# A change to a kernel

A Trainium2 kernel in raw Bass. Each change is traced through the code before it is run; then its result is given, and at the end why.

## The inputs

From the reference program:

~~~python
kernel_name = 'mk_pixart_resid_d1_seqx_r4_2f8f26'
~~~

The reference program's inputs, by name, type and shape:

~~~text
x: float32 [2, 1024, 256]
ctx_1024: float32 [2, 154, 256]
condB_tau: float32 [2]
fside_BxS2_0: float32 [2, 154]
L0_xcond_Wq: float32 [256, 256]
L0_xcond_bq: float32 [256]
L0_xcond_Wk: float32 [256, 256]
L0_xcond_bk: float32 [256]
L0_xcond_Wv: float32 [256, 256]
L0_xcond_bv: float32 [256]
L0_xcond_Wo: float32 [256, 256]
L0_xcond_bo: float32 [256]
L0_ffn_router_w: float32 [256, 8]
L0_ffn_router_b: float32 [8]
L0_ffn_w1: float32 [8, 256, 2048]
L0_ffn_b1: float32 [8, 2048]
L0_ffn_w2: float32 [8, 1024, 256]
L0_ffn_b2: float32 [8, 256]
~~~

## The kernel

This version passes the check below. Parts that the changes do not touch are left out, as marked.

~~~python
from contextlib import ExitStack
import numpy as np
import concourse.bass as bass
from concourse import mybir
ALU = mybir.AluOpType
ACT = mybir.ActivationFunctionType
AX_X = mybir.AxisListType.X
F32 = mybir.dt.float32
BF16 = mybir.dt.bfloat16
I32 = mybir.dt.int32
U32 = mybir.dt.uint32
P = 128
BATCH, SEQ, DIM = 2, 1024, 256
# ... lines 14 to 18 left out
EXPERTS, HIDDEN = 8, 1024
# ... lines 20 to 22 left out
TILES = TOKENS // P
# ... lines 24 to 26 left out
TPC = CHUNK // P
KD = DIM // P
GROUPS = HEADS // 4
PIECE = 32
PIECES = P // PIECE
WHOLE_TILES = 13
MIXED_TILES = 5
SLOT_TILES = WHOLE_TILES + MIXED_TILES
MIXED_AT = (3, 6, 9, 12, 15)
WHOLE_SLOTS = P * WHOLE_TILES
MIXED_PIECES = MIXED_TILES * PIECES
QUARTERS = 4
HQ = HIDDEN // QUARTERS
KH = HQ // P
# ... lines 41 to 47 left out
HEADS_PER_BANK = BANK // CTX
# ... lines 49 to 52 left out
EXPERT_W = KD * 2 * HQ + KH * DIM
# ... lines 54 to 60 left out
Q_AT = {1: (-1, 2), 2: (-1, 11), 3: (0, 9)}
TURN_X, PROJECT_0, PROJECT_1, LESS_HIGH_0, LESS_HIGH_1, LESS_MID_0, LESS_MID_1 = 0, 2, 4, 5, 6, 8, 9
HALF = HEADS // KD
PAIRS = len(Q_PARTS)
PROBS = 6
# ... lines 66 to 74 stand in the diff
ARGMAX_AT = {0: (CHUNKS_LAST, 2), 1: (CHUNKS_LAST, 6)}
RANK_AT = {0: (CHUNKS_LAST, 3), 1: (CHUNKS_LAST, 7)}
PLACE_AT = {0: (CHUNKS_LAST, 4), 1: (CHUNKS_LAST, 8)}
def constants():
    p = np.arange(P)
    parts = {
# ... lines 81 to 87 left out
        "slot_start": np.tile(P * np.arange(WHOLE_TILES), (P, 1)),
        "piece_start": np.tile(PIECE * np.arange(MIXED_PIECES), (P, 1)),
        "piece_back": np.tile((PIECE * (np.arange(MIXED_PIECES)[None, :] - np.arange(PIECES)[:, None])).reshape(1, -1), (P, 1)),
        "piece_lane": np.tile(PIECE * np.arange(PIECES), (P, 1)),
        "mixed_slot": P * np.arange(MIXED_TILES)[None, :] + p[:, None],
# ... lines 93 to 99 left out
    at, spans = 0, {}
# ... lines 101 to 106 left out
def build(nc, x, ctx_t, tau, delta, wq, bq, wk, bk, wv, bv, wo, bo, rw, rb, weights, b1, b2, const, ones, minus_ones, out,
# ... lines 108 to 110 left out
    with ctx:
        def sb(name, shape, dt=F32, stack=ctx):
            return stack.enter_context(nc.sbuf_tensor(name, shape, dt))
        def bank(name):
            return ctx.enter_context(nc.psum_tensor(name, [P, BANK], F32))
        def sem(name):
            return ctx.enter_context(nc.semaphore(name))
        consts = sb("consts", [P, CONSTANTS.shape[1]])
        slot_row = sb("slot_row", [P, 2, SLOT_TILES], U32)
        bias_row = sb("bias_row", [P, QUARTERS, MIXED_TILES], U32)
        tile_expert = sb("tile_expert", [1, WHOLE_TILES + MIXED_PIECES], I32)
# ... lines 122 to 127 left out
        b1_sb = sb("b1_sb", [P, QUARTERS * EXPERTS, HIDDEN_BLOCKS])
        b1_of = sb("b1_of", [P, WHOLE_TILES, QUARTERS, HIDDEN_BLOCKS])
        sb("first_experts", [P, EARLY_EXPERTS * EXPERT_W], stack=early)
# ... lines 131 to 190 left out
        before = sb("before", [P, CHUNKS, EXPERTS], BF16, early)
        chunk_count = sb("chunk_count", [P, EXPERTS], stack=early)
        place = sb("place", [P, TPC, EXPERTS], stack=early)
# ... lines 194 to 216 left out
        room_to_slot = sb("room_to_slot", [P, WHOLE_TILES], stack=early)
        lane_used = sb("lane_used", [P, PIECES], stack=early)
        lane_to_piece = sb("lane_to_piece", [P, PIECES, MIXED_PIECES], stack=early)
        unused = sb("unused", [P, SLOT_TILES], stack=early)
        spare = sb("spare", [P, 2, SLOT_TILES], stack=early)
        whole_ended = sb("whole_ended", [1, WHOLE_TILES, EXPERTS], stack=early)
        piece_ended = sb("piece_ended", [1, MIXED_PIECES, EXPERTS], stack=early)
        expert_f = sb("expert_f", [1, WHOLE_TILES + MIXED_PIECES], stack=early)
        mixed_ended = sb("mixed_ended", [P, MIXED_TILES, EXPERTS], stack=early)
        mixed_expert = sb("mixed_expert", [P, MIXED_TILES], stack=early)
# ... lines 227 to 240 stand in the diff
        piece_w1 = sb("piece_w1", [P, PIECES, KD * 2 * HQ])
        piece_w2 = sb("piece_w2", [P, PIECES, KH * DIM])
        b1_rows = nc.dram_tensor("b1_rows", (QUARTERS * EXPERTS, 2 * HQ), F32).ap()
        banks = [bank(f"bank{n}") for n in range(8)]
        score_ps, st_ps, o_ps, work_ps = banks[0:2], banks[2:4], banks[4:6], banks[6:8]
        h_ps, y_ps, xin_ps = banks[0:3], banks[3:6], banks[6:8]
# ... lines 247 to 257 left out
        s_b2 = sem("s_b2")
        b1_stored = sem("b1_stored")
        b1_turned = sem("b1_turned")
        b1_copied = sem("b1_copied")
        s_quarter = [sem(f"s_quarter{q}") for q in range(QUARTERS)]
# ... lines 263 to 271 left out
        gathered = [sem(f"gathered{n}") for n in range(GATHERS)]
# ... lines 273 to 338 left out
        rooms_done = sem("rooms_done")
        info_ready = sem("info_ready")
        routed = sem("routed")
        tables_done = sem("tables_done")
# ... lines 343 to 349 stand in the diff
        u_ready = sem("u_ready")
        w1_moved = sem("w1_moved")
        y_ready = sem("y_ready")
        y_added = sem("y_added")
        mixed_ready = sem("mixed_ready")
        w1_copied = sem("w1_copied")
# ... lines 356 to 364 stand in the diff
            return (c + 2) % 3
        def route_due(c, i, table):
            return [chunk for chunk, at in table.items() if (c, i) == at]
        def out_ps(t):
            n = t % TPC if t >= TILES - TPC else 0
            return (work_ps, score_ps, st_ps, o_ps)[n]
        def mixed(n):
            return n % SLOT_TILES in MIXED_AT
        def mixed_count(n):
            q, j = divmod(n, SLOT_TILES)
            return MIXED_TILES * q + sum(at <= j for at in MIXED_AT)
        def whole_count(n):
            return n + 1 - mixed_count(n)
        def tile_at(n):
            j = n % SLOT_TILES
            return WHOLE_TILES + MIXED_AT.index(j) if mixed(j) else whole_count(j) - 1
        def last_mixed(n):
            return max((i for i in range(n) if mixed(i)), default=None)
        def mixed_at(m):
            return m // MIXED_TILES * SLOT_TILES + MIXED_AT[m % MIXED_TILES]
        def whole_at(w):
            return [i for i in range(QUARTERS * SLOT_TILES) if not mixed(i)][w]
        def next_mixed(n):
            i = next((i for i in range(n + 1, QUARTERS * SLOT_TILES) if mixed(i)), None)
            back = -1 if last_mixed(n + 1) is None else last_mixed(n + 1)
            return (None, 0, 0) if mixed(n) or i is None else (i, n - back - 1, i - back - 1)
        def downs(n):
            first = [last_mixed(n)] if mixed(n) and last_mixed(n) is not None else []
            return first, [n - 2] if n >= 2 and not mixed(n - 2) else []
        steps_all = QUARTERS * SLOT_TILES
        down_order = sum((sum(downs(n), []) for n in range(steps_all)), [])
# ... lines 396 to 418 stand in the diff
            else:
                engine.wait_ge(u_ready, whole_count(n))
        STEPS = SCORE_BANKS * TPC
        SCHEDULE = [(c, i) for c in range(-1, CHUNKS) for i in range(STEPS)] + [(CHUNKS, 0), (CHUNKS, 1)]
        def due(c, i, step):
            chunk, n = divmod(STEPS * (c - 1) + i - step, STEPS)
# ... lines 425 to 427 left out
        def unit_due(c, i, lag):
            chunk, unit = divmod(STEPS * c + i - UNIT_AT - lag, STEPS)
# ... lines 430 to 434 left out
        def q_ps(c):
            return o_ps if c == 2 else work_ps
        def max_due(c, i):
            return [(c - at[0], m) for m, at in enumerate(MAX_AT) if i == at[1] and 0 <= c - at[0] < CHUNKS]
        def stack_at(h):
            return KD * (h % HALF) + h // HALF
        def score_step(i):
            bank_of, t = divmod(i, TPC)
            m, n = divmod(bank_of, HALF_BANKS)
            first = HEADS_PER_BANK * n
            return t, m, first, min(HEADS_PER_BANK, HALF - first)
# ... lines 446 to 448 left out
        def _(sp):
# ... lines 450 to 462 left out
            def load_first_q(m):
                for n, part in enumerate(Q_PARTS):
                    if part == 0:
                        continue
                    if n == Q_PARTS.index(1):
                        sp.wait_ge(first_mid, m + 1)
                    if n == Q_PARTS.index(2):
                        sp.wait_ge(first_low, m + 1)
                    sp.dma_start(q_rows(0, n)[:, m::KD, :], q_split[:, 0, m, part, :]).then_inc(first_q_loaded[m], 16)
            def load_q(c):
                if c >= 3:
                    sp.wait_ge(st_ready, UNITS * (c - 2))
                for n, part in enumerate(Q_PARTS):
                    if n == 0:
                        sp.wait_ge(q_high, KD * (c + 1))
                    if n == Q_PARTS.index(1):
                        sp.wait_ge(q_mid, KD * c)
                    if n == Q_PARTS.index(2):
                        sp.wait_ge(q_low, KD * c)
                    sp.dma_start(q_rows(c, n), q_split[:, c % 2, :, part, :]).then_inc(q_loaded[c], 16)
            def load_k(b):
                sp.wait_ge(k_split_done, b + 1)
                for n, part in enumerate(K_PARTS):
# ... lines 486 to 492 left out
            def load_experts(q, first, last):
                for e in range(first, last):
                    sp.dma_start(w_sb[:, (q % 2) * EXPERTS + e, :], weights[q, :, e, :]).then_inc(s_quarter[q], 16)
# ... lines 496 to 538 left out
            sp.dma_start(b2_sb[:, :, :].rearrange("p e n -> p (e n)"),
                         b2.rearrange("(o n) -> o n", o=1).to_broadcast([P, EXPERTS * DIM])).then_inc(s_b2, 16)
            sp.wait_ge(b1_copied, 1)
            sp.dma_start(b1_rows.rearrange("e (m n) -> (e m) n", n=P), b1_t[:, :]).then_inc(b1_stored, 16)
            for e in range(EXPERTS):
                sp.wait_ge(xin_ready, 2 * e + 2)
                load_experts(1, e, e + 1)
            for q in range(2, QUARTERS):
                sp.wait_ge(y_ready, SLOT_TILES * (q - 1))
                load_experts(q, 0, EXPERTS)
        @block.gpsimd
        def _(pool):
            pool.memset(row_buf[:, 0, :], 0.0).then_inc(pool_ready, 1)
            pool.memset(minus_half[:, :], -0.5).then_inc(pool_ready, 1)
            pool.memset(k_stack[0:STACK, :, :, CTX:CTX_PAD], 0.0).then_inc(pool_ready, 1)
            pool.memset(v_main[:, :, :, :], 0.0).then_inc(pool_ready, 1)
            pool.memset(v_rest[:, :, :, :, :], 0.0).then_inc(pool_ready, 1)
            def power(var, rstd, mv, t0, n, signal):
                pool.tensor_scalar(var[:, t0:t0 + n], mv[:, t0:t0 + n, 1], EPS, None, ALU.add).then_inc(pool_step, 1)
                count[0] += 1
                pool.wait_ge(pool_step, count[0])
                pool.tensor_tensor(rstd[:, t0:t0 + n], var[:, t0:t0 + n], minus_half[:, 0:n],
                                   ALU.pow).then_inc(signal, 1)
            count = [0]
# ... lines 563 to 567 left out
            def add_bo(c):
# ... lines 569 to 572 left out
                pool.tensor_tensor(at, at, bo_sb[:, :].rearrange("p (o n) -> p o n", o=1).to_broadcast([P, TPC, DIM]),
                                   ALU.add).then_inc(x_biased, 1)
# ... lines 575 to 594 left out
            for b in range(BATCH):
                pool.wait_ge(v_copied, b + 1)
                pool.tensor_tensor(v_main[:, b, :, 0:HDIM], v_tmp[:, b, 0, :].rearrange("p (h d) -> p h d", d=HDIM),
                                   bv_sb[:, :].rearrange("p (h d) -> p h d", d=HDIM), ALU.add).then_inc(v_done, 1)
                pool.tensor_tensor(v_tmp[:, b, 1, :], v_tmp[:, b, 1, :], bv_sb[:, :], ALU.add).then_inc(v_biased, 1)
# ... lines 600 to 641 left out
                                   const_of("token_number")[:, t:t + 1], ALU.is_equal, ALU.mult).then_inc(last_hots, 1)
            pool.wait_ge(routed, 1)
            pool.wait_ge(zeros_stored, 16)
            for n in range(TPC):
                pool.wait_ge(rows_stored[n], 16 * CHUNKS)
# ... lines 647 to 712 stand in the diff
                        left.remove(i - last_quarter)
            for j in left:
                store_out(j)
            pool.wait_ge(s_out, 16 * SLOT_TILES)
        @block.tensor
        def _(pe):
            def keep_busy(n, ps):
                for _ in range(n):
                    pe.matmul(ps[:, :], warm[:, 0:P], warm[:, :], start=True, stop=True)
            pe.wait_ge(warm_ready, 1)
            keep_busy(WARM_UPS, st_ps[0])
# ... lines 724 to 752 left out
            def scores(c, i):
# ... lines 754 to 771 left out
                t, m, first, heads = score_step(i)
                if c == 0 and i >= BUSY_FROM:
                    keep_busy(1, score_bank(c, i))
                for n in range(heads):
                    at = KD * (first + n) + m
# ... lines 777 to 816 left out
            def values_rest(c, g):
# ... lines 818 to 823 left out
                pe.matmul(o_ps[group % 2][:, :], v_rest[:, c // 2, g, :, :].rearrange("p j n -> p (j n)"),
                          probs[:, UNITS_PER_GROUP * group % PROBS, :], start=True, stop=False,
                          skip_group_check=True).then_inc(pv_done, 1)
            def values(c, g):
# ... lines 828 to 830 left out
                for j in range(4):
                    pe.matmul(o_ps[group % 2][32 * j:32 * j + 32, :], v_main[:, c // 2, 4 * g + j, :],
                              probs[:, (n + j) % PROBS, :], start=False, stop=True,
                              skip_group_check=True).then_inc(pv_done, 1)
            def rank(c, ps):
# ... lines 836 to 853 left out
                for t in range(TPC - 1):
                    pe.matmul(ranks[:, EXPERTS * (t + 1):].rearrange("p (t e) -> p t e", e=EXPERTS), ones_b[:, :],
                              all_tiles(onehot_b[:, TPC * c + t, :], TPC - 1 - t), start=False, stop=False)
                pe.matmul(ranks.rearrange("p (t e) -> p t e", e=EXPERTS), ones_b[:, :], all_tiles(before[:, c, :], TPC),
# ... lines 858 to 863 stand in the diff
                        pe.wait_ge(last_hots, t - (TILES - TPC) + 1)
                    ins = pe.matmul(ps[:, 0:P], room_hot[:, t, :], token_at[:, t, :], start=(t == first), stop=(t == last - 1))
                ins.then_inc(signal, 1)
            def turn_o(t):
# ... lines 868 to 871 left out
                elif t > 0 and c < CHUNKS - 1:
# ... lines 873 to 882 left out
            def turn_on(t):
# ... lines 884 to 886 left out
                elif t % TPC >= 2 and t < TILES - TPC:
# ... lines 888 to 915 left out
            def route(t):
# ... lines 917 to 919 left out
                elif t < TILES - TPC:
# ... lines 921 to 940 left out
            project_k(1, o_ps)
# ... lines 942 to 952 left out
            keep_busy(BUSY_BEFORE_SCORES, score_ps[1])
# ... lines 954 to 979 left out
            keep_busy(BUSY_BEFORE_O, score_ps[1])
# ... lines 981 to 988 left out
            keep_busy(BUSY_BEFORE_FIRST, score_ps[1])
# ... lines 990 to 993 left out
            keep_busy(BUSY_BEFORE_RANK, o_ps[1])
# ... lines 995 to 997 left out
            keep_busy(BUSY_BEFORE_REST, o_ps[1])
            collect(TILES - TPC, TILES, work_ps[1], rest_ready)
            keep_busy(BUSY_BEFORE_ROOMS, o_ps[1])
            pe.wait_ge(rooms_done, 2)
            pe.matmul(st_ps[0][:, 0:WHOLE_TILES], room_tokens[:, :], room_to_slot[:, :], start=True, stop=True)
            for c in range(PIECES):
                for lane in range(PIECES):
                    ins = pe.matmul(st_ps[0][PIECE * c:PIECE * (c + 1), WHOLE_TILES:SLOT_TILES],
                                    room_tokens[:, PIECE * lane:PIECE * (lane + 1)], lane_to_piece[:, lane, c::PIECES],
                                    start=(lane == 0), stop=(lane == PIECES - 1))
            ins.then_inc(info_ready, 1)
            keep_busy(BUSY_BEFORE_FFN, o_ps[1])
            experts = [None] * WHOLE_TILES
            def load_expert(n):
                experts[n] = pe.value_load(tile_expert[0:1, n:n + 1], min_val=0, max_val=EXPERTS - 1)
            def expert_weights(n, first, last):
                which = n // SLOT_TILES % 2 * EXPERTS + experts[tile_at(n)]
                return w_sb[:, bass.ds(which, 1), first:last].rearrange("p o n -> p (o n)")
            def turn_in(j):
                pe.wait_ge(gathered[j % GATHERS], 16 * (j // GATHERS + 1))
                if j >= 2:
                    pe.wait_ge(xin_copied, j - 1)
                if j >= 4 and mixed(j - 4):
                    pe.wait_ge(ut_copied, mixed_count(j - 4))
                for k in range(KD):
                    ins = pe.transpose(xin_ps[j % 2][:, P * k:P * (k + 1)], slot_in[:, j % GATHERS, P * k:P * (k + 1)], ident)
                ins.then_inc(xin_ready, 1)
            def up(n):
                q, j = divmod(n, SLOT_TILES)
                if n >= RING and mixed(n - RING):
                    pe.wait_ge(biased, mixed_count(n - RING))
                elif n >= RING:
                    pe.wait_ge(u_ready, whole_count(n - RING))
# ... lines 1031 to 1042 stand in the diff
                                            slot_xt[:, tile_at(n), k, PIECE * c:PIECE * (c + 1)],
                                            piece_w1[:, c, 2 * HQ * k:2 * HQ * (k + 1)], start=(k == 0), stop=(k == KD - 1))
                else:
                    pe.wait_ge(w1_moved, whole_count(n))
                    for m in range(HIDDEN_BLOCKS):
                        for k in range(KD):
                            ins = pe.matmul(h_ps[j % RING][:, P * m:P * (m + 1)], w1_now[:, whole_count(n) % 2, k, P * m:P * (m + 1)],
                                            slot_xt[:, tile_at(n), k, :], start=(k == 0), stop=(k == KD - 1))
                ins.then_inc(h_ready, 1)
            def turn_u(n):
                pe.wait_ge(mixed_ready, mixed_count(n))
# ... lines 1054 to 1057 left out
                ins.then_inc(ut_ready, 1)
            def down(n):
                d = downs_before(n)
                if d >= RING:
                    pe.wait_ge(y_added, d - RING + 1)
# ... lines 1063 to 1069 stand in the diff
                                            mixed_ut[:, k, PIECE * c:PIECE * (c + 1)],
                                            piece_w2[:, c, DIM * k:DIM * (k + 1)], start=(k == 0), stop=(k == KH - 1))
                else:
                    pe.wait_ge(u_ready, whole_count(n))
                    for k in range(KH):
                        ins = pe.matmul(y_ps[d % RING][:, 0:DIM], act_ut[:, whole_count(n) % RING, k, :],
                                        expert_weights(n, at + DIM * k, at + DIM * (k + 1)), start=(k == 0), stop=(k == KH - 1))
                ins.then_inc(y_ready, 1)
            pe.wait_ge(tables_done, 1)
# ... lines 1079 to 1082 left out
            for n in range(QUARTERS * SLOT_TILES):
                mixed_down, whole_down = downs(n)
# ... lines 1085 to 1093 left out
                if n + 2 < WHOLE_TILES:
                    load_expert(n + 2)
                if n >= 1 and mixed(n - 1):
# ... lines 1097 to 1102 left out
        def _(act):
# ... lines 1104 to 1126 left out
            def load_first_high(m, pairs):
                act.wait_ge(q_high, m + 1)
                for n, part in enumerate(Q_PARTS):
# ... lines 1130 to 1148 left out
            def copy_o(c, g):
# ... lines 1150 to 1153 left out
                act.activation(attn_t[:, c % 2, g, :], o_ps[group % 2][:, :], ACT.Copy).then_inc(o_copied, 1)
# ... lines 1155 to 1214 left out
            def copy_in(j):
                act.wait_ge(xin_ready, j + 1)
                act.activation(slot_xt[:, tile_at(j), :, :].rearrange("p k n -> p (k n)"), xin_ps[j % 2][:, 0:DIM],
                               ACT.Copy).then_inc(xin_copied, 1)
            experts = [None] * (WHOLE_TILES + MIXED_PIECES)
            def load_expert(n):
                experts[n] = act.value_load(tile_expert[0:1, n:n + 1], min_val=0, max_val=EXPERTS - 1)
            def move_w1(n):
                q = n // SLOT_TILES
                act.wait_ge(s_quarter[q], 16 * EXPERTS)
                if q == 0:
                    load_expert(tile_at(n))
                if whole_count(n) > 2:
                    act.wait_ge(h_ready, whole_at(whole_count(n) - 3) + 1)
                act.activation(w1_now[:, whole_count(n) % 2, :, :].rearrange("p k n -> p (k n)"),
                               w_sb[:, bass.ds(q % 2 * EXPERTS + experts[tile_at(n)], 1), 0:KD * 2 * HQ].rearrange("p o n -> p (o n)"),
                               ACT.Copy).then_inc(w1_moved, 1)
            def copy_w1(n, c):
                q = n // SLOT_TILES
                at = WHOLE_TILES + PIECES * (tile_at(n) - WHOLE_TILES) + c
                act.wait_ge(s_quarter[q], 16 * EXPERTS)
                if q == 0:
                    load_expert(at)
                if last_mixed(n) is not None:
                    act.wait_ge(h_ready, last_mixed(n) + 1)
                act.activation(piece_w1[:, c, :], w_sb[:, bass.ds(q % 2 * EXPERTS + experts[at], 1), 0:KD * 2 * HQ].rearrange("p o n -> p (o n)"),
                               ACT.Copy).then_inc(w1_copied, 1)
            def gates(n):
# ... lines 1243 to 1245 left out
                if mixed(n):
                    act.wait_ge(biased, mixed_count(n))
                    act.activation(gate[:, n % 2, :, :], hidden[:, KH:2 * KH, :], ACT.Sigmoid).then_inc(gate_ready, 1)
                else:
                    act.wait_ge(h_ready, n + 1)
                    q = n // SLOT_TILES
                    if q == 0:
                        act.wait_ge(b1_placed, whole_count(n))
                    for m in range(KH):
                        ins = act.activation(gate[:, n % 2, m, :], h_ps[j % RING][:, P * (KH + m):P * (KH + m + 1)], ACT.Sigmoid,
                                             bias=b1_of[:, tile_at(n), q, KH + m:KH + m + 1])
                    ins.then_inc(gate_ready, 1)
            def copy_ut(n):
                act.wait_ge(ut_ready, mixed_count(n))
                if last_mixed(n) is not None:
                    act.wait_ge(y_ready, downs_before(last_mixed(n)) + 1)
                act.activation(mixed_ut[:, :, :].rearrange("p k n -> p (k n)"), xin_ps[n % 2][:, 0:DIM],
                               ACT.Copy).then_inc(ut_copied, 1)
            act.wait_ge(tables_done, 1)
# ... lines 1265 to 1268 left out
            copy_w1(mixed_at(0), 0)
            copy_in(0)
            copy_w1(mixed_at(0), 1)
            copy_in(1)
            for n in range(QUARTERS * SLOT_TILES):
                if 1 <= n and n + 1 < QUARTERS * SLOT_TILES and not mixed(n + 1):
# ... lines 1275 to 1281 stand in the diff
                gates(n)
        @block.vector
        def _(dve):
            count = [0]
            def step(ins):
                ins.then_inc(dve_step, 1)
                count[0] += 1
            def settle():
                dve.wait_ge(dve_step, count[0])
# ... lines 1291 to 1316 left out
            def rest_of_first_q(m):
                dve.wait_ge(q_high, m + 1)
                dve.scalar_tensor_tensor(q_rest[:, m, :], work_ps[m][:, :], bq_sb[:, m:m + 1], q_split[:, 0, m, 0, :],
                                         ALU.add, ALU.subtract).then_inc(q_rest_done, 1)
# ... lines 1321 to 1325 left out
            def scale_k(b, ps):
                for m in range(KD):
                    dve.wait_ge(k_ready, KD * b + m + 1)
                    ins = dve.tensor_scalar(k_full[:, b, m, :], ps[m][:, 0:CTX_PAD], bk_sb[:, m:m + 1], tau_sb[:, b:b + 1],
                                            ALU.add, ALU.mult)
# ... lines 1331 to 1351 left out
            scale_k(1, o_ps)
# ... lines 1353 to 1361 left out
            def maxes(c, i):
                n = STEPS * c + i
                t, m, first, k = score_step(i)
                dve.wait_ge(score_ready, n + 1)
                dve.tensor_reduce(row_max[:, c % 2, m, t, first:first + k],
# ... lines 1367 to 1384 left out
            def residual(t):
# ... lines 1386 to 1392 left out
                dve.tensor_tensor(row_buf[:, t % TPC, DIM:2 * DIM], out_ps(t)[0][:, 0:DIM], x_sb[:, t, :],
                                  ALU.add).then_inc(x2_done, 1)
# ... lines 1395 to 1403 left out
            def logits_of(t):
# ... lines 1405 to 1407 left out
                dve.tensor_tensor(logits[:, t, :], out_ps(t)[0][:, 0:EXPERTS], rb_sb[:, :], ALU.add).then_inc(logits_done, 1)
# ... lines 1409 to 1425 left out
            def count_before(c):
                dve.wait_ge(onehot_done, c)
                step(dve.tensor_reduce(chunk_count[:, :], onehot_b[:, TPC * (c - 1):TPC * c, :].rearrange("p t e -> p e t"),
                                       AX_X, ALU.add))
# ... lines 1430 to 1432 left out
                dve.tensor_tensor(before[:, c, :], before[:, c - 1, :], chunk_count[:, :], ALU.add).then_inc(before_done, 1)
            def place_of(c, ps):
                at = slice(TPC * c, TPC * (c + 1))
                dve.wait_ge(rank_ready, c + 1)
                dve.tensor_tensor(place[:, :, :], ps[:, 0:TPC * EXPERTS].rearrange("p (t e) -> p t e", e=EXPERTS),
                                  onehot_b[:, at, :], ALU.mult).then_inc(rank_read, 1)
                dve.wait_ge(rank_read, c + 1)
                step(dve.tensor_reduce(slot[:, at], place[:, :, :], AX_X, ALU.add))
                settle()
                step(dve.tensor_scalar(room[:, at], slot[:, at], -(P - 1) / 2, ROUND_AT, ALU.add, ALU.add))
# ... lines 1443 to 1492 left out
            step(dve.tensor_scalar(rounded[:, :], totals, (PIECE - 1) / 2, ROUND_PIECE, ALU.add, ALU.add))
# ... lines 1494 to 1496 left out
            step(dve.tensor_scalar(full[:, :], need, -(P - PIECE) / 2, ROUND_AT, ALU.add, ALU.add))
# ... lines 1498 to 1500 left out
            step(dve.scalar_tensor_tensor(nearly[:, :], wanted[:, 0:EXPERTS], float(P - PIECE), need, ALU.add, ALU.is_equal))
# ... lines 1502 to 1504 left out
            step(dve.tensor_tensor_scan(wanted_sum[:, 1:2 * EXPERTS + 1], const_of("one16"), wanted[:, :], 0.0, ALU.mult, ALU.add))
# ... lines 1506 to 1510 left out
            step(dve.tensor_tensor(whole, given[:, 0:EXPERTS], given[:, EXPERTS:2 * EXPERTS], ALU.add))
            settle()
            step(dve.tensor_tensor(short[:, :], need, whole, ALU.subtract))
            step(dve.tensor_tensor_scan(whole_end[:, :], const_of("one16")[:, 0:EXPERTS], whole, 0.0, ALU.mult, ALU.add))
# ... lines 1515 to 1518 left out
            step(dve.tensor_tensor_scan(pieces_end[:, :], const_of("one16")[:, 0:EXPERTS], in_pieces[:, :], 0.0, ALU.mult, ALU.add))
# ... lines 1520 to 1528 left out
            step(dve.tensor_reduce(room_plan[:, :], plan[:, :, :], AX_X, ALU.add))
            settle()
            step(dve.tensor_tensor(room_at[:, :], room_plan[:, :], const_of("within_room"), ALU.add))
# ... lines 1532 to 1540 left out
            dve.scalar_tensor_tensor(lane_to_piece[:, :, :], const_of("piece_back").rearrange("p (l u) -> p l u", l=PIECES),
                                     room_at[:, 2:3],
                                     lane_used[:, :].rearrange("p (l o) -> p l o", o=1).to_broadcast([P, PIECES, MIXED_PIECES]),
# ... lines 1544 to 1548 left out
            step(dve.tensor_tensor(whole_ended[:, :, :], starts(const_of("slot_start"), 1, WHOLE_TILES),
                                   ends(whole_end, 1, WHOLE_TILES), ALU.is_ge))
            step(dve.tensor_tensor(piece_ended[:, :, :], starts(const_of("piece_start"), 1, MIXED_PIECES),
                                   ends(pieces_end, 1, MIXED_PIECES), ALU.is_ge))
            settle()
            step(dve.tensor_reduce(expert_f[:, 0:WHOLE_TILES], whole_ended[:, :, :], AX_X, ALU.add))
            step(dve.tensor_reduce(expert_f[:, WHOLE_TILES:], piece_ended[:, :, :], AX_X, ALU.add))
            settle()
            dve.tensor_scalar(tile_expert[:, :], expert_f[:, :], float(EXPERTS - 1), None, ALU.min).then_inc(tables_done, 1)
            dve.wait_ge(rest_ready, 1)
            dve.wait_ge(first_copied, 1)
            dve.tensor_tensor(room_tokens[:, :], work_ps[1][:, 0:P], first_tokens[:, :], ALU.add).then_inc(rooms_done, 1)
# ... lines 1561 to 1569 left out
            dve.scalar_tensor_tensor(slot_row[:, :, :], both(token_of), -1.0, spare[:, :, :], ALU.add,
                                     ALU.add).then_inc(routed, 1)
            step(dve.tensor_tensor(mixed_ended[:, :, :], starts(const_of("mixed_slot"), P, MIXED_TILES),
                                   ends(pieces_end, P, MIXED_TILES), ALU.is_ge))
            settle()
            step(dve.tensor_reduce(mixed_expert[:, :], mixed_ended[:, :, :], AX_X, ALU.add))
            settle()
            for q in range(QUARTERS):
                ins = dve.tensor_scalar(bias_row[:, q, :], mixed_expert[:, :], float(EXPERTS - 1), float(EXPERTS * q), ALU.min, ALU.add)
            ins.then_inc(tables_done, 1)
            experts = [None] * (WHOLE_TILES + MIXED_PIECES)
            def load_expert(n):
                experts[n] = dve.value_load(tile_expert[0:1, n:n + 1], min_val=0, max_val=EXPERTS - 1)
            def bias(n):
                j = n % SLOT_TILES
# ... lines 1585 to 1593 stand in the diff
                if mixed(n):
                    if mixed_count(n) > 1:
                        dve.wait_ge(ut_ready, mixed_count(n) - 1)
                    dve.tensor_tensor(mixed_u[:, :], hidden[:, 0:KH, :].rearrange("p m n -> p (m n)"),
                                      gate[:, n % 2, :, :].rearrange("p m n -> p (m n)"), ALU.mult).then_inc(mixed_ready, 1)
                else:
                    if whole_count(n) > RING:
                        dve.wait_ge(y_ready, downs_before(whole_at(whole_count(n) - 1 - RING)) + 1)
                    if q == 0:
                        dve.wait_ge(b1_placed, whole_count(n))
                    for m in range(KH):
                        ins = dve.scalar_tensor_tensor(act_ut[:, whole_count(n) % RING, m, :], h_ps[j % RING][:, P * m:P * (m + 1)],
                                                       b1_of[:, tile_at(n), q, m:m + 1], gate[:, n % 2, m, :],
                                                       ALU.add, ALU.mult)
                    ins.then_inc(u_ready, 1)
            def add_y(n):
# ... lines 1610 to 1618 stand in the diff
                if last_mixed(n) is not None:
                    dve.wait_ge(h_ready, last_mixed(n) + 1)
                dve.wait_ge(s_quarter[0], 16 * EXPERTS)
                dve.tensor_copy(piece_w1[:, c, :], w_sb[:, bass.ds(experts[at], 1), 0:KD * 2 * HQ].rearrange("p o n -> p (o n)")
                                ).then_inc(w1_copied_dve, 1)
            def copy_w2(n, c):
                q = n // SLOT_TILES
                dve.wait_ge(s_quarter[q], 16 * EXPERTS)
                if last_mixed(n) is not None:
                    dve.wait_ge(y_ready, downs_before(last_mixed(n)) + 1)
                at = WHOLE_TILES + PIECES * (tile_at(n) - WHOLE_TILES) + c
                if q == 0 and experts[at] is None:
                    load_expert(at)
                dve.tensor_copy(piece_w2[:, c, :], w_sb[:, bass.ds(q % 2 * EXPERTS + experts[at], 1),
# ... lines 1633 to 1642 stand in the diff
                copy_w2(mixed_at(0), c)
            for n in range(QUARTERS * SLOT_TILES):
                mixed_down, whole_down = downs(n)
                for i in mixed_down:
# ... lines 1647 to 1663 stand in the diff
    import concourse.bacc as _bacc
    from concourse.bass_utils import run_bass_kernel_spmd as _run
    a = {name: np.ascontiguousarray(value) for name, value in inputs.items()}
    ctx_t = np.zeros((BATCH, DIM, CTX_PAD), np.float32)
    ctx_t[:, :, :CTX] = a["ctx_1024"].transpose(0, 2, 1)
    w1 = a["L0_ffn_w1"].reshape(EXPERTS, KD, P, 2, QUARTERS, HQ).transpose(4, 2, 0, 1, 3, 5)
    w2 = a["L0_ffn_w2"].reshape(EXPERTS, QUARTERS, KH, P, DIM).transpose(1, 3, 0, 2, 4)
    arrays = {
# ... lines 1672 to 1680 left out
        "weights": np.concatenate([w1.reshape(QUARTERS, P, EXPERTS, -1), w2.reshape(QUARTERS, P, EXPERTS, -1)], axis=3),
        "b1": a["L0_ffn_b1"].reshape(EXPERTS, 2, QUARTERS, KH, P).transpose(4, 2, 0, 1, 3).reshape(P, -1),
# ... lines 1683 to 1702 left out
~~~

## The check

Each version is built for the chip and then run in the instruction-level simulator with its race detector on. The run must end, and the outputs must be finite and agree with the reference within bounds. A version can fail by a data race, a semaphore race, a deadlock, NaN or inf, wrong values, a read of memory that it has not written, or a refusal by the build. The simulator fills memory that was never written with NaN and refuses most reads of bytes that still belong to an earlier tile. The race detector takes semaphore waits and drains, with what follows from them, as order. Queue order serves between TensorE's matmuls and transposes, except in the row-tile case below; on another engine it does not order a compute instruction's write after an earlier compute instruction's read, whatever the distance. It also counts as data races, when nothing orders them, two engines on one PSUM bank and 32-partition quadrant, reads included; two matmuls from different row tiles of one tiling mode into one bank and quadrant; and two Pool instructions in which different Q7 cores both read or both write the same 16 partitions, the cores being counted from each operand's start partition. A wait on an engine's compute instruction covers its earlier compute instructions. Most reads of SBUF or PSUM bytes last written under another tensor's name are refused, padding included.

## Change 1, to the kernel above

~~~diff
--- before.py
+++ after.py
@@ -66,9 +66,10 @@
 WARM_UPS = 20
 BUSY_BEFORE_SCORES, BUSY_FROM = 14, 4
 BUSY_BEFORE_O, BUSY_BEFORE_FIRST, BUSY_BEFORE_RANK = 5, 8, 4
-BUSY_BEFORE_REST, BUSY_BEFORE_ROOMS, BUSY_BEFORE_FFN = 10, 2, 18
-GATHERS = 4
+BUSY_BEFORE_REST, BUSY_BETWEEN_REST, BUSY_BEFORE_ROOMS, BUSY_BEFORE_FFN = 10, 3, 2, 16
+GATHERS = 7
 RING = 3
+B2_LAG = 11
 ROUND_AT = 1.5 * 2.0 ** 30
 ROUND_PIECE = 1.5 * 2.0 ** 28
 MAX_TILES = TOKENS // P
@@ -227,14 +228,14 @@
         early.close()
         w_sb = sb("w_sb", [P, 2 * EXPERTS, EXPERT_W])
         b2_sb = sb("b2_sb", [P, EXPERTS, DIM])
+        w1_now = sb("w1_now", [P, 2, KD, 2 * HQ])
         slot_in = sb("slot_in", [P, GATHERS, 2 * DIM])
-        w1_now = sb("w1_now", [P, 2, KD, 2 * HQ])
         hidden = sb("hidden", [P, HIDDEN_BLOCKS, P])
         gate = sb("gate", [P, 2, KH, P])
         act_ut = sb("act_ut", [P, RING, KH, P])
         y_acc = sb("y_acc", [P, SLOT_TILES, DIM])
         slot_xt = sb("slot_xt", [P, SLOT_TILES, KD, P])
-        bias_in = sb("bias_in", [P, 3, 2 * HQ])
+        bias_in = sb("bias_in", [P, 2, 2 * HQ])
         b2_in = sb("b2_in", [P, 2, DIM])
         mixed_u = sb("mixed_u", [P, HQ])
         mixed_ut = sb("mixed_ut", [P, KH, P])
@@ -343,7 +344,7 @@
         b1_placed = sem("b1_placed")
         xin_ready = sem("xin_ready")
         xin_copied = sem("xin_copied")
-        y_started = sem("y_started")
+        b2_added = sem("b2_added")
         h_ready = sem("h_ready")
         biased = sem("biased")
         gate_ready = sem("gate_ready")
@@ -356,9 +357,10 @@
         w1_copied_dve = sem("w1_copied_dve")
         w1_copied_pool = sem("w1_copied_pool")
         w2_copied = sem("w2_copied")
+        w2_copied_pool = sem("w2_copied_pool")
         ut_ready = sem("ut_ready")
         ut_copied = sem("ut_copied")
-        bias_gathered = [sem(f"bias_gathered{n}") for n in range(3)]
+        bias_gathered = [sem(f"bias_gathered{n}") for n in range(2)]
         b2_gathered = [sem(f"b2_gathered{n}") for n in range(2)]
         block = ctx.enter_context(nc.Block())
         def stack_slot(c):
@@ -396,23 +398,16 @@
         down_order += [last_mixed(steps_all), steps_all - 2, steps_all - 1]
         def downs_before(n):
             return down_order.index(n)
-        def act_pieces(n):
+        def w1_pieces(n, pieces):
             i, at, steps = next_mixed(n)
-            count = 0 if i is None or last_mixed(n) is None else 3 if i < SLOT_TILES else 2
-            return [(i, c) for c in range(count) if c * steps // count == at]
-        def dve_pieces(n):
-            i, at, steps = next_mixed(n)
-            return [(i, 3)] if i is not None and last_mixed(n) is not None and i < SLOT_TILES and at == 0 else []
-        def pool_pieces(n):
-            i, at, steps = next_mixed(n)
-            return [(i, c) for c in (2, 3) if i >= SLOT_TILES and at == c - 2] if i is not None else []
-        def w2_pieces(n, late):
+            if i is None or last_mixed(n) is None:
+                return []
+            return [(i, c) for k, c in enumerate(pieces) if k * steps // len(pieces) == at]
+        def w2_pieces(n, pieces):
             back = last_mixed(n + 1)
             if back is None or mixed_count(back) == 1:
                 return []
-            last = mixed_count(back) == QUARTERS * MIXED_TILES
-            places = ((0, False), (0, True), (1, False), (1, True)) if last else ((0, False), (0, True), (1, False), (2, False))
-            return [(back, c) for c, place in enumerate(places) if place == (n - back, late)]
+            return [(back, c) for k, c in enumerate(pieces) if k == n - back]
         def wait_gated(engine, n):
             if mixed(n):
                 engine.wait_ge(mixed_ready, mixed_count(n))
@@ -647,66 +642,74 @@
             def gather(j):
                 if j >= GATHERS:
                     pool.wait_ge(xin_ready, j - GATHERS + 1)
-                    pool.wait_ge(y_started, j - GATHERS + 1)
+                    pool.wait_ge(y_added, downs_before(j - GATHERS) + 1)
                 pool.indirect_dma_start(slot_in[:, j % GATHERS, :], None, rows,
                                         bass.IndirectOffsetOnAxis(slot_row[:, 0, tile_at(j):tile_at(j) + 1], 0)).then_inc(gathered[j % GATHERS], 16)
-            def gather_bias(q, m):
-                at = MIXED_TILES * q + m
-                if at >= 3:
-                    pool.wait_ge(biased, at - 2)
-                pool.indirect_dma_start(bias_in[:, at % 3, :], None, b1_rows,
-                                        bass.IndirectOffsetOnAxis(bias_row[:, q, m:m + 1], 0)).then_inc(bias_gathered[at % 3], 16)
-            def gather_b2(m):
+            def gather_bias(n):
+                m = mixed_count(n) - 1
+                q, at = divmod(m, MIXED_TILES)
                 if m >= 2:
-                    pool.wait_ge(y_started, MIXED_AT[m - 2] + 1)
+                    pool.wait_ge(biased, m - 1)
+                pool.indirect_dma_start(bias_in[:, m % 2, :], None, b1_rows,
+                                        bass.IndirectOffsetOnAxis(bias_row[:, q, at:at + 1], 0)).then_inc(bias_gathered[m % 2], 16)
+            def gather_b2(j):
+                m = mixed_count(j) - 1
+                if m >= 2:
+                    pool.wait_ge(b2_added, MIXED_AT[m - 2] + 1)
                 pool.indirect_dma_start(b2_in[:, m % 2, :], None, b2.rearrange("(e n) -> e n", n=DIM),
                                         bass.IndirectOffsetOnAxis(bias_row[:, 0, m:m + 1], 0)).then_inc(b2_gathered[m % 2], 16)
-            experts = [None] * MIXED_PIECES
-            def copy_w1(n, c):
-                at = PIECES * (tile_at(n) - WHOLE_TILES) + c
-                q = n // SLOT_TILES
-                if q == 1:
-                    experts[at] = pool.value_load(tile_expert[0:1, WHOLE_TILES + at:WHOLE_TILES + at + 1], min_val=0, max_val=EXPERTS - 1)
-                pool.wait_ge(s_quarter[q], 16 * EXPERTS)
-                pool.wait_ge(h_ready, last_mixed(n) + 1)
-                pool.tensor_copy(piece_w1[:, c, :], w_sb[:, bass.ds(q % 2 * EXPERTS + experts[at], 1),
-                                                         0:KD * 2 * HQ].rearrange("p o n -> p (o n)")).then_inc(w1_copied_pool, 1)
-            def start_y(j):
-                pool.wait_ge(gathered[j % GATHERS], 16 * (j // GATHERS + 1))
-                now = slot_in[:, j % GATHERS, :]
+            def add_b2(j):
                 at = tile_at(j)
                 if mixed(j):
                     m = at - WHOLE_TILES
                     pool.wait_ge(b2_gathered[m % 2], 16 * (m // 2 + 1))
                     added = b2_in[:, m % 2, :]
                 else:
+                    pool.wait_ge(s_b2, 16)
                     expert = pool.value_load(tile_expert[0:1, at:at + 1], min_val=0, max_val=EXPERTS - 1)
                     added = b2_sb[:, bass.ds(expert, 1), :].rearrange("p o n -> p (o n)")
-                pool.tensor_tensor(y_acc[:, at, :], now[:, DIM:2 * DIM], added, ALU.add).then_inc(y_started, 1)
+                pool.wait_ge(y_added, downs_before(j) + 1)
+                pool.tensor_tensor(y_acc[:, at, :], y_acc[:, at, :], added, ALU.add).then_inc(b2_added, 1)
+            experts = [None] * MIXED_PIECES
+            def piece_weights(n, c, first, last):
+                at = PIECES * (tile_at(n) - WHOLE_TILES) + c
+                q = n // SLOT_TILES
+                if experts[at] is None:
+                    experts[at] = pool.value_load(tile_expert[0:1, WHOLE_TILES + at:WHOLE_TILES + at + 1], min_val=0, max_val=EXPERTS - 1)
+                pool.wait_ge(s_quarter[q], 16 * EXPERTS)
+                return w_sb[:, bass.ds(q % 2 * EXPERTS + experts[at], 1), first:last].rearrange("p o n -> p (o n)")
+            def copy_w1(n, c):
+                pool.wait_ge(h_ready, last_mixed(n) + 1)
+                pool.tensor_copy(piece_w1[:, c, :], piece_weights(n, c, 0, KD * 2 * HQ)).then_inc(w1_copied_pool, 1)
+            def copy_w2(n, c):
+                pool.wait_ge(y_ready, downs_before(last_mixed(n)) + 1)
+                pool.tensor_copy(piece_w2[:, c, :], piece_weights(n, c, KD * 2 * HQ, EXPERT_W)).then_inc(w2_copied_pool, 1)
             def store_out(j):
                 pool.wait_ge(y_added, downs_before(SLOT_TILES * (QUARTERS - 1) + j) + 1)
                 pool.indirect_dma_start(out, bass.IndirectOffsetOnAxis(slot_row[:, 1, tile_at(j):tile_at(j) + 1], 0), y_acc[:, tile_at(j), :],
                                         None).then_inc(s_out, 16)
             for j in range(GATHERS):
                 gather(j)
-            pool.wait_ge(tables_done, 2)
-            pool.wait_ge(b1_stored, 16)
-            pool.wait_ge(s_b2, 16)
-            for j in range(SLOT_TILES):
-                for m in range(MIXED_TILES):
-                    if j == MIXED_AT[m] - 2:
-                        gather_bias(0, m)
-                        gather_b2(m)
-                start_y(j)
-                if j + GATHERS < SLOT_TILES:
-                    gather(j + GATHERS)
+                if j == 3:
+                    pool.wait_ge(tables_done, 2)
+                    pool.wait_ge(b1_stored, 16)
+                    gather_bias(mixed_at(0))
             last_quarter = SLOT_TILES * (QUARTERS - 1)
             left = [n - last_quarter for n in down_order if n >= last_quarter]
-            for n in range(SLOT_TILES - 2, QUARTERS * SLOT_TILES):
-                for i, c in pool_pieces(n):
+            for n in range(QUARTERS * SLOT_TILES):
+                for i, c in w2_pieces(n, (2, 3)):
+                    copy_w2(i, c)
+                for i, c in w1_pieces(n, (2, 3)):
                     copy_w1(i, c)
-                if mixed(n + 2) and n + 2 >= SLOT_TILES and n + 2 < QUARTERS * SLOT_TILES:
-                    gather_bias((n + 2) // SLOT_TILES, MIXED_AT.index((n + 2) % SLOT_TILES))
+                if n + 2 < QUARTERS * SLOT_TILES and mixed(n + 2) and mixed_count(n + 2) > 1:
+                    gather_bias(n + 2)
+                if 0 <= n - B2_LAG + 2 < SLOT_TILES and mixed(n - B2_LAG + 2):
+                    gather_b2(n - B2_LAG + 2)
+                if 0 <= n - B2_LAG < SLOT_TILES:
+                    add_b2(n - B2_LAG)
+                for i in sum(downs(n), []):
+                    if i + GATHERS < SLOT_TILES:
+                        gather(i + GATHERS)
                 for i in sum(downs(n - 2), []):
                     if i >= last_quarter:
                         store_out(i - last_quarter)
@@ -858,6 +861,8 @@
                           start=False, stop=True).then_inc(rank_ready, 1)
             def collect(first, last, ps, signal):
                 for t in range(first, last):
+                    if t > TILES - TPC:
+                        keep_busy(BUSY_BETWEEN_REST, o_ps[1])
                     if t < TILES - TPC:
                         pe.wait_ge(hots_done, t + 1)
                     else:
@@ -1031,12 +1036,10 @@
                 if j == 0:
                     pe.wait_ge(s_quarter[q], 16 * EXPERTS)
                 if mixed(n):
-                    of_first = min(mixed_count(n), MIXED_TILES)
-                    of_others = mixed_count(n) - of_first
-                    pe.wait_ge(w1_copied, 3 * of_first - 1 + 2 * of_others)
-                    pe.wait_ge(w1_copied_dve, of_first + 1)
-                    if of_others:
-                        pe.wait_ge(w1_copied_pool, 2 * of_others)
+                    pe.wait_ge(w1_copied, 2 * mixed_count(n))
+                    pe.wait_ge(w1_copied_dve, 2)
+                    if mixed_count(n) > 1:
+                        pe.wait_ge(w1_copied_pool, 2 * (mixed_count(n) - 1))
                     for c in range(PIECES):
                         for k in range(KD):
                             ins = pe.matmul(h_ps[j % RING][PIECE * c:PIECE * (c + 1), :],
@@ -1063,7 +1066,9 @@
                 at = KD * 2 * HQ
                 if mixed(n):
                     pe.wait_ge(ut_copied, mixed_count(n))
-                    pe.wait_ge(w2_copied, PIECES * mixed_count(n))
+                    pe.wait_ge(w2_copied, 2 + 2 * mixed_count(n))
+                    if mixed_count(n) > 1:
+                        pe.wait_ge(w2_copied_pool, 2 * (mixed_count(n) - 1))
                     for c in range(PIECES):
                         for k in range(KH):
                             ins = pe.matmul(y_ps[d % RING][PIECE * c:PIECE * (c + 1), 0:DIM],
@@ -1275,7 +1280,7 @@
                     move_w1(n + 1)
                 if n + 2 < SLOT_TILES:
                     copy_in(n + 2)
-                for i, c in act_pieces(n):
+                for i, c in w1_pieces(n, (0, 1)):
                     copy_w1(i, c)
                 if n >= 1 and mixed(n - 1):
                     copy_ut(n - 1)
@@ -1585,9 +1590,9 @@
                 dve.wait_ge(h_ready, n + 1)
                 if mixed_count(n) > 1:
                     dve.wait_ge(mixed_ready, mixed_count(n) - 1)
-                dve.wait_ge(bias_gathered[(mixed_count(n) - 1) % 3], 16 * ((mixed_count(n) - 1) // 3 + 1))
+                dve.wait_ge(bias_gathered[(mixed_count(n) - 1) % 2], 16 * ((mixed_count(n) - 1) // 2 + 1))
                 dve.tensor_tensor(hidden[:, :, :].rearrange("p m n -> p (m n)"), h_ps[j % RING][:, :],
-                                  bias_in[:, (mixed_count(n) - 1) % 3, :], ALU.add).then_inc(biased, 1)
+                                  bias_in[:, (mixed_count(n) - 1) % 2, :], ALU.add).then_inc(biased, 1)
             def gated(n):
                 q, j = divmod(n, SLOT_TILES)
                 dve.wait_ge(gate_ready, n + 1)
@@ -1610,9 +1615,12 @@
                 j = n % SLOT_TILES
                 d = downs_before(n)
                 dve.wait_ge(y_ready, d + 1)
+                start = y_acc[:, tile_at(n), :]
                 if n < SLOT_TILES:
-                    dve.wait_ge(y_started, j + 1)
-                dve.tensor_tensor(y_acc[:, tile_at(n), :], y_ps[d % RING][:, 0:DIM], y_acc[:, tile_at(n), :], ALU.add).then_inc(y_added, 1)
+                    start = slot_in[:, j % GATHERS, DIM:2 * DIM]
+                elif n < 2 * SLOT_TILES:
+                    dve.wait_ge(b2_added, j + 1)
+                dve.tensor_tensor(y_acc[:, tile_at(n), :], y_ps[d % RING][:, 0:DIM], start, ALU.add).then_inc(y_added, 1)
             def copy_w1(n, c):
                 at = WHOLE_TILES + PIECES * (tile_at(n) - WHOLE_TILES) + c
                 load_expert(at)
@@ -1633,10 +1641,12 @@
                                                         KD * 2 * HQ:].rearrange("p o n -> p (o n)")).then_inc(w2_copied, 1)
             dve.wait_ge(s_b1, 16)
             dve.wait_ge(tables_done, 2)
-            for w in range(WHOLE_TILES):
+            def place_b1(w):
                 load_expert(w)
                 dve.tensor_copy(b1_of[:, w, :, :], b1_sb[:, :, :].rearrange("p (q e) m -> p q e m", q=QUARTERS)[:, :, bass.ds(experts[w], 1), :]
                                 .rearrange("p q o m -> p q (o m)")).then_inc(b1_placed, 1)
+            place_b1(0)
+            place_b1(1)
             copy_w1(mixed_at(0), 2)
             copy_w1(mixed_at(0), 3)
             for c in range(PIECES):
@@ -1647,17 +1657,13 @@
                     add_y(i)
                 if mixed(n):
                     bias(n)
-                for i, c in w2_pieces(n, False):
-                    copy_w2(i, c)
                 gated(n)
                 for i in whole_down:
                     add_y(i)
-                for i, c in dve_pieces(n):
-                    copy_w1(i, c)
-                for i, c in w2_pieces(n, True):
+                if n + 2 < SLOT_TILES and not mixed(n + 2):
+                    place_b1(whole_count(n + 2) - 1)
+                for i, c in w2_pieces(n, (0, 1)):
                     copy_w2(i, c)
-                if n == SLOT_TILES + 2:
-                    dve.wait_ge(y_started, SLOT_TILES)
             for i in down_order[-3:]:
                 add_y(i)
 def kernel(**inputs):
~~~

### Trace

1. Hunks in order.
- Constants: `GATHERS` 4 to 7, `B2_LAG = 11`, and new busy counts.
- SBUF: `w1_now` and `slot_in` swap places, `slot_in` grows, `bias_in` goes from 3 to 2.
- Semaphores: `y_started` becomes `b2_added`; `w2_copied_pool` is new; `bias_gathered` has two.
- Schedules: `w1_pieces(n, pieces)` and `w2_pieces(n, pieces)` replace four helpers.
- Pool: `start_y` goes; `add_b2`, `copy_w2` and a single loop over 72 steps come in.
- PE: `collect` gets busy matmuls on `o_ps[1]`; `up` and `down` get new counts.
- ACT: pieces 0 and 1 only.
- DVE: `bias_in` modulo 2, `add_y` starts from `slot_in`, `place_b1` is deferred, and w2 pieces are 0 and 1.

2. Space. `slot_in` grows from 8192 to 14336 B and `bias_in` shrinks from 6144 to 4096 B, a net 4096 B. The printed late tensors add up to: `w_sb` 98304, `b2_sb` 8192, `w1_now` 8192, `slot_in` 14336, `hidden` 2048, `gate` 2048, `act_ut` 3072, `y_acc` 18432, `slot_xt` 18432, `bias_in` 4096, `b2_in` 2048, `mixed_u` and `mixed_ut` 2048, `piece_w1` 16384, `piece_w2` 8192. That is 205824 B of about 212992. The persistent ones (`consts`, lines 122-127) are partly left out, so the total stays open, as does the overlap of moved buffers with early tensors.

3. Down order, by hand from `downs`: n=2: 0; 3: 1; 4: 2; 6: 3,4; 7: 5; 9: 6,7; 10: 8; 12: 9,10; 13: 11; 15: 12,13; 16: 14; 18: 16; 19: 17; 20: 18; 21: 15,19. Tile 15 is the nineteenth down; the eighteenth is tile 18.

4. Does a gather overwrite a live `slot_in` row? `gather(7)` waits `xin_ready` 1 and `y_added` 1, after `add_y(0)` read slot 0. `gather(10)` is at Pool n=6 and waits for tile 3's add (`y_added` 4), available from step 6, while tile 10 is turned about two steps before its use. The last, `gather(17)`, sits at n=12 and waits for tile 10. `add_y` reads `slot_in` after `y_ready`, behind PE's wait on `gathered`. Both directions close, without a cycle.

5. Is `y_acc` ordered between DVE and Pool? `add_b2(j)` waits `y_added >= downs_before(j)+1`; `add_y(18+j)` waits `b2_added` j+1. j=0: Pool n=11, DVE n=20. j=15: Pool n=26, DVE adds tile 33 at n=39. j=17: Pool n=28, DVE n=37. For tiles 36 and up, `down` waits `y_added, d - RING + 1`, which covers the older DVE write. Ordered.

6. Bias rings. `gather_bias` for m=2 waits `biased` 2 although slot 0 needs only 1. The code says `pool.wait_ge(biased, m - 1)`, so for m=2 it waits 1; the first figure is wrong and 1 is the correct one. That is the previous user of slot 0. DVE waits 16*(m//2+1). The last, m=19 (tile 69), waits 18. `gather_b2` runs at n=12, 15, 18, 21, 24, and m=2 waits `b2_added` 4, met by `add_b2(3)` at n=14. No semaphore has two outstanding rounds.

7. w1 counts. Mixed tile 3: ACT 2, DVE 2. Tile 6: steps=2, pieces at n=4 and 5 on ACT and Pool. Tile 21: steps=5, at n=16 and 18. `up` asks ACT for 2*count, DVE for 2, and Pool for 2*(count-1); for tile 69 that is 40, 2, 38. Pool waits `h_ready` of the previous mixed tile, so `piece_w1` is free. Match.

8. w2 counts. DVE gives 4 before the loop, then 2 each: `2 + 2 * mixed_count`. Pool gives 2*(count-1). Tile 6's copies stand at n=6 and 7; tile 69's at 69 and 70. Pool waits `y_ready` for the previous mixed down, so `piece_w2` is free as a destination.

9. The source of that copy is another matter: who overwrites the `w_sb` rows Pool now reads? SP says `sp.wait_ge(y_ready, SLOT_TILES * (q - 1))`, then loads quarter q. For q=2 it waits 18 and fills half 0, which holds quarter 0. Pool reads half 0 in `copy_w2(15, 2)` at n=15 and `copy_w2(15, 3)` at n=16. By step 3, `y_ready` 18 is tile 18's down, at step 20.

10. What orders DVE's copies of tile 15 before that load? `down(18)` waits `u_ready` for tile 18, which DVE increments at n=18, after its w2 copies at 15 and 16. For Pool there is no such link. `w2_copied_pool` 8 is awaited by `down(15)`, which comes after the eighteenth down; `down(12)` asks only 6, the copies at n=12 and 13. The last `gathered` comes from n=12. Tile 15's `bias_gathered` was issued at n=13. `b2_added` is first awaited by DVE in `add_y(18)`, after `y_ready` 18. `w1_copied_pool` from n=16 is awaited by `up(21)`.

11. Does `up(21)` precede `down(18)` on PE? The PE loop body is partly left out. The printed parts fit `up(n)` in step n: ACT spreads w1 pieces up to step i-1, and DVE handles mixed downs, then `bias(n)`, in step n. Then `down(18)` at step 20 comes first, and SP's DMA write to half 0 has no ordering against Pool's read. The same recurs at q=3: wait 36 is tile 36's down, while Pool's `copy_w2(33, 3)` at n=34 is tied only to `down(33)`. In the former code Pool copied only w1 pieces, whose waits sit in `up`, ahead of the counted down. The Trainium skill's big-picture page says engines run independently and meet only through semaphores, so Pool's usual earliness is no order.

12. Remaining places. `place_b1` runs for tiles 0 and 1 before the loop, then at n for n+2, up to tile 17 at n=15; ACT and DVE wait `b1_placed`. `keep_busy` in `collect` writes `o_ps[1]`, while the collection accumulates in `work_ps[1]`, another bank. ACT's expert values for pieces 0 and 1, and DVE's, are loaded in quarter 0; Pool tests `is None`. These close.

13. Weighing: rings, counts and accumulators hold. Step 9's read of `w_sb` by Pool against SP's reload lacks an ordering wait, unless the hidden PE order puts `up(21)` before `down(18)`. Space and overlap with early tensors are lesser unknowns. The forecast is a data race on `w_sb`.

Verdict before the run: it fails with a data race (chance of passing: 27 in 100).

### Result

The version failed with a data race.

~~~text
RaceCondition: Single-core race (core 0)
WRITE(w_sb) without proper synchronization with prior op READ(w_sb) which is Pool instruction #133, but this WRITE is only synchronized with Pool instructions through #128. The current op is SDMA packets on HWDGE queue of SP (qSPDynamicHW) engines 0,1,2,3,4,5,6,7,8,9,10,11,12,13,14,15 (#97 on engine 0).
Prior Instruction I-747 :  PL TensorCopy out=[dt.float32@piece_w2_set+1536:[[2048, 128], [1, 512]]] in=[dt.float32@w_sb_set:R[Pool_tmp_752][[24576, 128], [1, 512]]]  update:S[w2_copied_pool]++1
Current Instruction I-202 :  SP DMACopy out=[dt.float32@w_sb_set+10752:[[24576, 128], [1, 1536]]] in=[dt.float32@in_weights_dram_set+3156480:[[12288, 128], [1, 1536]]] queue=qSPDynamicHW mode=Copy oob_is_err=True cce_op=AluOpType.bypass single_packet=False ant_dge_precooked=True  update:S[s_quarter2]+=16
~~~

## Trying a fix

Steps 9 and 10 found it: Pool #133 is a `copy_w2` of piece 3 (`piece_w2_set+1536`); SP's `s_quarter2` load of expert slot 7 is ordered only through Pool #128. SP must also wait for the replaced half's last Pool copy: `w2_copied_pool` 8, then 18 for quarter 3.

~~~diff
--- before.py
+++ after.py
@@ -541,4 +541,5 @@
             for q in range(2, QUARTERS):
                 sp.wait_ge(y_ready, SLOT_TILES * (q - 1))
+                sp.wait_ge(w2_copied_pool, 2 * (MIXED_TILES * (q - 1) - 1))
                 load_experts(q, 0, EXPERTS)
         @block.gpsimd
~~~

Counts 8 and 18 are the Pool copies for tiles 15 and 33, at Pool steps 16 and 34. Neither needs the quarter being loaded, so no cycle appears. The ninth and nineteenth increments follow the counted ones through `y_ready` of `down(15)` and `down(33)`. No space is added. A second fault in later quarters, among `y_acc`, bias rings or stores, remains possible, but the traced orders there close, so passing is likelier. Chance of passing: 87 in 100.

The patched version passed the check.

The run confirms that this wait closes the race and that no second fault follows; the patched version was not run on a chip. It cures the fault: SP's refill now follows Pool's last reads of the old quarter. The kept `y_ready` line still covers the PE reads and DVE's copies. The change keeps all its parts; the refill only gives up running ahead of a late Pool. No other printed place needs the wait.

## Why change 1 failed

A refill must follow each engine's last read of the old half, and a count of downs covers only copies that some wait, direct or through another engine, puts before a counted down. Before the change DVE made all four copies ahead of the `u_ready` increment that `down(18)` awaits; Pool has no such link.

A chip has the same hazard: the Trainium skill's big-picture page says engines synchronize only through semaphores, so a late Pool would copy quarter-2 weights. That corruption was not run.

The trace in hindsight. The forecast was right. Steps 9 and 10 decided it. Step 11 overstates where it says `copy_w2(33, 3)` is "tied only to `down(33)`": Pool's later `copy_w1(39, 2)`, also at n=34, is covered by `up(39)`, which waits `w1_copied_pool` 20. That too likely falls after tile 36's down, so the q=3 gap stands, though no run showed it alone; the patched version waits there as well. Step 6 first gave `biased` 2 for m=2 and corrected it to 1 itself. Step 11 rested on the left-out PE loop order; the message's ordering only through an earlier Pool instruction bears that order out. Step 2's open space total is settled too, since the version built and ran.

To carry over. When a copy out of a reloaded weight buffer moves to another engine, check that the reload's wait covers that engine's last read. If the wait counts completions, list them in issue order, because a deferred consumer can fall just outside the count.
